# A change to a kernel

A Trainium2 kernel in raw Bass. Each change is traced through the code before it is run; then its result is given, and at the end why.

## The inputs

From the reference program:

~~~python
kernel_name = 'mk_gps_d1_gnn_r8_8b9cd9'
~~~

The reference program's inputs, by name, type and shape:

~~~text
x: float32 [6250, 512]
src: int32 [100000]
dst: int32 [100000]
L0_gnn_W_self: float32 [512, 512]
L0_gnn_W_neigh: float32 [512, 512]
L0_gnn_bias: float32 [512]
L0_gnn_gamma: float32 [512]
L0_gnn_beta: float32 [512]
L0_mix_w_qkv: float32 [1536, 512]
L0_mix_w_out: float32 [512, 512]
L0_mix_b_out: float32 [512]
L0_ffn_gate_w: float32 [8, 512]
L0_ffn_gate_b: float32 [8]
L0_ffn_sw1: float32 [2, 256, 512]
L0_ffn_sb1: float32 [2, 256]
L0_ffn_sw2: float32 [2, 512, 256]
L0_ffn_sb2: float32 [2, 512]
L0_ffn_rw1: float32 [8, 256, 512]
L0_ffn_rb1: float32 [8, 256]
L0_ffn_rw2: float32 [8, 512, 256]
L0_ffn_rb2: float32 [8, 512]
~~~

## The kernel

This version passes the check below. Parts that the changes do not touch are left out, as marked.

~~~python
from contextlib import ExitStack
import concourse.bass as bass
from concourse import mybir
ALU = mybir.AluOpType
ACT = mybir.ActivationFunctionType
AX_X = mybir.AxisListType.X
F32 = mybir.dt.float32
F16 = mybir.dt.float16
I32 = mybir.dt.int32
U32 = mybir.dt.uint32
N, D = 6250, 512
E_EDGES = 100000
T = 125
NT = N // T
G = 2
NG = NT // G
GT = G * T
KC = D // 128
SLOTS = 17
SPAN = SLOTS * 128
EPAD = E_EDGES + SPAN
EP, EC = 125, E_EDGES // 125
NE, FE = 8, 256
NS = 2
# ... lines 25 to 30 stand in the diff
SPLIT = 9
NEWTON = 3
# ... lines 33 to 36 left out
KVQ, SN, GW, W1, W2, HB, MH, KBOUND = range(8)
FFB = 4 * KC * FE
HELD = 4
OVER = NS + NE - HELD
def gps_layer_kernel(nc, x, edges, dst_flat, w_kv, w_q, w_sn, w_out, w_gate, w_1, w_2, b_1, b_2, rows, gate_b, out):
    table = nc.dram_tensor("table", [N, 2 * D], F16).ap()
    xnt = nc.dram_tensor("xnt", [NG, 128, 2 * KC * GT], F16).ap()
    x2d = nc.dram_tensor("x2d", [NG, 128, G * D], F32).ap()
# ... lines 45 to 51 stand in the diff
            return ctx.enter_context(nc.sbuf_tensor(name, shape, dt))
        names = """
            dst_in kv_in q_in sn_in wg_in ff_in0 ff_in1 small_in wout_in
            consts iota_set ident_set
            mx_done mx_turned mx_spread mx_scale w_conv_hi w_conv_lo ff_out ff_back
# ... lines 57 to 61 left out
            xt_in xg_in q_ps q_neg q_exp q_relu q_phi q_u den_ps q_den q_rec q_hat q_hi q_lo
            e_in0 e_in1 gathered_a0 gathered_a1 gathered_b0 gathered_b1 onehot0 onehot1
# ... lines 64 to 70 stand in the diff
        sem = {n: ctx.enter_context(nc.semaphore(n)) for n in names}
        def pair(name):
# ... lines 73 to 75 left out
        blocks = sb("Wff", [128, NS + NE + 1, FFB], F16)
        Wff = blocks[:, 1:NS + NE + 1]
# ... lines 78 to 84 stand in the diff
        beta_bc = sb("beta_bc", [128, D], F32)
        gateb_bc = sb("gateb_bc", [128, NE], F32)
        ident = sb("ident", [128, 128], F32)
        blk = sb("blk", [128, 128], F32)
        ones = sb("ones", [128, 1], F32)
        ones16 = sb("ones16", [128, 1], F16)
        half = sb("half", [128, 1], F32)
        tiny = sb("tiny", [128, 1], F32)
        zeros16 = sb("zeros16", [1, D], F16)
# ... lines 94 to 97 left out
        ohs = sb("ohs", [128, SLOTS * T + SLOTS * T % 2], F16)
        ohc = [sb(f"ohc{j}", [128, T], F16) for j in range(G)]
        no_nodes = ohs[:, 0:2 * NE * CAP // 128].bitcast(I32)
        after = ohs[0:T, 0:2 * 3 * 2 * NT].bitcast(F32).rearrange("p (r n) -> p r n", r=3)
        row2 = ohs[0:T, 2 * 6 * NT:2 * 6 * NT + 2 * 64].bitcast(F32).rearrange("p (r n) -> p r n", r=4)
        mx = sb("mx", [128, 24], F32)
        mg = sb("mg", [128, 8], F32)
# ... lines 105 to 118 left out
        dg = sb("dg", [T, 2, 2], F32)
# ... lines 120 to 128 left out
        chosen = sb("chosen", [T, 2, NE], F16)
        before = sb("before", [T, NE], F16)
        place = sb("place", [T, 2, NE], F32)
# ... lines 132 to 138 stand in the diff
        pos = pos_all[0:T]
        yi = [sb(f"yi{b}", [128, 4], I32) for b in range(2)]
# ... lines 141 to 144 left out
        idx = sb("idx", [128, 4], I32)
        sched2 = sb("sched2", [T, 16], I32)
        RING = SLOTS * 2 * D // 2
        region1 = sb("region1", [128, RING], F32)
        ring = [over[:, 0:2 * RING].rearrange("p (s n) -> p s n", s=SLOTS),
                region1[:, :].bitcast(F16).rearrange("p (s n) -> p s n", s=SLOTS)]
# ... lines 151 to 157 stand in the diff
            v = region[0:parts, at[0]:at[0] + words]
            at[0] += words
            assert at[0] <= region.shape[1]
            return v if dt == F32 else v.bitcast(dt)
# ... lines 162 to 174 left out
        ysb = carve(region1, 2 * D).rearrange("p (c n) -> p c n", c=2)
# ... lines 176 to 179 left out
        region2 = sb("region2", [128, 11168], F32)
# ... lines 181 to 191 left out
        d_i = first_i.bitcast(I32)
        junk = carve(region2, EC)
        n_i = junk.bitcast(I32)
        diag = carve(region2, 8, parts=8)
        largest = carve(region2, 1, parts=8)
        thr_col = carve(region2, 1)
# ... lines 198 to 203 stand in the diff
        xTg = carve(region2, 2 * KC * GT, F16).rearrange("p (s k n) -> p s k n", s=2, k=KC)
        qe = carve(region2, KC * GT).rearrange("p (k n) -> p k n", k=KC)
        hh = carve(region2, G * D)
        qr = hh[:, 0:KC * GT].rearrange("p (k n) -> p k n", k=KC)
        hh = hh[0:T, :].rearrange("p (j n) -> p j n", j=G)
        qh = carve(region2, 2 * KC * GT, F16).rearrange("p (s k n) -> p s k n", s=2, k=KC)
# ... lines 210 to 223 left out
        bank = [ctx.enter_context(nc.psum_tensor(f"bank{b}", [128, 512], F32)) for b in range(8)]
# ... lines 225 to 245 left out
        raw_sn = region2[:, 4096:8192]
        halves_sn = [slice(h * KC * D, (h + 1) * KC * D) for h in range(2)]
        wlist = [(raw_k, Wk.rearrange("p s k n -> p s (k n)"), KVQ),
# ... lines 249 to 255 stand in the diff
        edge_row = bank[2][0:1, 128:128 + NT + 2]
        def of_ff(b, h):
            lo = h * half_ff
            return Wff[:, b, lo:lo + half_ff].rearrange("p (s n) -> p s n", s=2)
        wmm = nc.tensor.matmul
# ... lines 261 to 264 left out
        def past(i):
            return not isinstance(i, int) or i > 0
        def of(eng, value):
            return value if isinstance(value, int) else eng.to_reg(value)
        block = ctx.enter_context(nc.Block())
        @block.sync
        def _(sp):
            def nodes(i):
                for j in range(G):
                    if past(i):
                        sp.wait_ge(sem["ln_out"], 2 * i + j - 1)
                    sp.dma_start(xa[j][0:T16], x[bass.ds(i * GT + j * T, T16), :]).then_inc(pair("x_in")[j], 16)
                    sp.dma_start(xa[j][T16:T], x[bass.ds(i * GT + j * T + T16, T - T16), :]).then_inc(pair("x_in")[j], 16)
# ... lines 278 to 285 left out
            sp.dma_start(raw_q, w_q).then_inc(sem["q_in"], 16)
# ... lines 287 to 293 stand in the diff
            sp.dma_start(raw_sn, w_sn).then_inc(sem["sn_in"], 16)
# ... lines 295 to 314 left out
            for n in range(OVER):
# ... lines 316 to 319 left out
                part = slice(b * FFB, (b + 1) * FFB)
# ... lines 321 to 323 left out
            def edge_steps(g, j):
# ... lines 325 to 327 left out
                lo = sp.value_load(rounds[0:1, j, bass.ds(g, 1)], min_val=0, max_val=4000)
                hi = sp.value_load(rounds[0:1, j, bass.ds(g + 1, 1)], min_val=1, max_val=4000)
                with sp.Fori(lo, hi) as r:
# ... lines 331 to 333 left out
                    off = nc.s_assert_within((first + (r - lo) * SPAN) * 2, 0, 2 * E_EDGES,
# ... lines 335 to 354 left out
                sp.dma_start(x2d[bass.ds(i, 1), :, :].rearrange("a p n -> (a p) n"), x2_all.rearrange("p j n -> p (j n)")).then_inc(sem["x2_out"], 16)
# ... lines 356 to 358 left out
                sp.dma_start(table2[bass.ds(i * G * 128, G * 128), :].rearrange("(j p) n -> p j n", j=G), tab2_all).then_inc(sem["rows2_out"], 16)
                sp.wait_ge(sem["tt_sb"], 2 * i + 2)
                sp.dma_start(x2t[bass.ds(i, 1), :, :].rearrange("a p n -> (a p) n"), tT.rearrange("p s k n -> p (s k n)")).then_inc(sem["x2t_out"], 16)
# ... lines 362 to 379 left out
            group(NG - 2, NG - 3, NG - 1, None)
# ... lines 381 to 414 stand in the diff
            def load_turned(i, b, used=True):
                if used:
                    sp.wait_ge(sem["d_f1"], 2 * i - 2)
                sp.dma_start(tTd[b].rearrange("p s k n -> p (s k n)"), x2t[bass.ds(i, 1), :, :].rearrange("a p n -> (a p) n")).then_inc(pair("dt_in")[b], 16)
            def load_x2(i, b, used=True):
                if used:
                    sp.wait_ge(sem["d_res"], 2 * i - 2)
                sp.dma_start(acc[b].rearrange("p j n -> p (j n)"), x2d[bass.ds(i, 1), :, :].rearrange("a p n -> (a p) n")).then_inc(pair("dx_in")[b], 16)
# ... lines 423 to 434 left out
        def _(pool):
            pool.memset(ident[:], 0.0).then_inc(sem["ident_set"], 1)
            pool.memset(blk[:], 0.0).then_inc(sem["ident_set"], 1)
            pool.wait_ge(sem["ident_set"], 2)
            pool.affine_select(out=ident[:], in_=ident[:], compare_op=ALU.not_equal, fill=1.0, base=0,
                               pattern=[[-1, 128]], channel_multiplier=1).then_inc(sem["ident_set"], 1)
            for h in range(2):
                pool.wait_ge(sem["ident_set"], 3 + h)
                pool.memset(blk[64 * h:64 * h + 64, 64 * h:64 * h + 64], 1.0).then_inc(sem["ident_set"], 1)
            pool.wait_ge(sem["ident_set"], 5)
            pool.iota(iota_i[:], [[1, T]], base=0, channel_multiplier=0).then_inc(sem["ident_set"], 1)
            pool.memset(tri[:], 1.0).then_inc(sem["ident_set"], 1)
# ... lines 447 to 455 stand in the diff
                    pool.dma_start(table[bass.ds(i * GT + j * T, T), :], tab[b][j]).then_inc(pair("tab_out")[j], 16)
# ... lines 457 to 488 left out
            pool.indirect_dma_start(
                out=d_i[0:NT + 1, :], out_offset=None, in_=dst_flat[0:E_EDGES].rearrange("(p c) -> p c", p=EP),
                in_offset=bass.IndirectOffsetOnAxis(ap=start_i[0:NT + 1, :].bitcast(U32), axis=0),
            ).then_inc(sem["edge_rows"], 16)
            rows_b(1, 1)
            with pool.Fori(1, (NG - 3) // 2) as m:
                for b in range(2):
# ... lines 496 to 501 stand in the diff
                lo = pool.value_load(rounds[0:1, j, bass.ds(g, 1)], min_val=0, max_val=4000)
                hi = pool.value_load(rounds[0:1, j, bass.ds(g + 1, 1)], min_val=1, max_val=4000)
                with pool.Fori(lo, hi) as r:
                    edges_in, rows_free = pool.to_reg((r + 1) * 16), pool.to_reg(r + 1)
                    pool.wait_ge(sem["consts"], 1)
                    pool.wait_ge(pair("e_in")[j], edges_in)
                    pool.wait_ge(pair("agg_half")[j], rows_free)
                    for s in range(SPLIT):
                        pool.indirect_dma_start(
                            out=ring[j][:, s, :], out_offset=None, in_=table,
                            in_offset=bass.IndirectOffsetOnAxis(ap=ebuf[j][:, 2 * s:2 * s + 1].bitcast(U32), axis=0),
                        ).then_inc(pair("gathered_a")[j], 16)
                    pool.wait_ge(sem["consts"], 1)
                    pool.wait_ge(pair("agg_ps")[j], rows_free)
                    for s in range(SPLIT, SLOTS):
                        pool.indirect_dma_start(
# ... lines 518 to 533 stand in the diff
            pool.wait_ge(sem["xt_out"], 16 * NG)
# ... lines 535 to 541 stand in the diff
            gathers(2, 1)
# ... lines 543 to 555 stand in the diff
                for c in range(2):
                    rows_free = of(pool, 2 * r - 1 + c)
                    pool.wait_ge(sem["consts"], 1)
                    if past(r):
                        pool.wait_ge(sem["ct_ps"], rows_free)
                    pool.indirect_dma_start(
                        out=tg[:, c, :], out_offset=None, in_=table2,
                        in_offset=bass.IndirectOffsetOnAxis(ap=idx[:, 2 * turn + c:2 * turn + c + 1].bitcast(U32), axis=0),
                    ).then_inc(sem["g_in"], 16)
            pool.wait_ge(sem["sched2_set"], 1)
            total = pool.value_load(sched2[0:1, NE:NE + 1], min_val=2 * NE, max_val=400)
            pool.wait_ge(sem["ix_in"], 16)
# ... lines 568 to 573 left out
                    pool.wait_ge(sem["consts"], 1)
                    pool.wait_ge(sem["ix_in"], list_in)
# ... lines 576 to 578 left out
            pool.wait_ge(sem["consts"], 1)
            pool.wait_ge(sem["y_st"], all_out)
            last_in = pool.to_reg((total + 1) // 2 * 64 + 32)
            pool.wait_ge(sem["consts"], 1)
            pool.wait_ge(sem["g_in"], last_in)
            pool.wait_ge(sem["x2_out"], 16 * NG)
            pool.wait_ge(sem["x2t_out"], 16 * NG)
            for k in range(NS):
                pool.dma_start(sb2[:, k, :], b_2[NE + k:NE + k + 1, :].partition_broadcast(T)).then_inc(sem["b2_in"], 16)
            def chosen_rows(i, b, used=True):
# ... lines 589 to 593 left out
                pool.wait_ge(sem["consts"], 1)
                pool.wait_ge(sem["yi_set"], slots_in)
                for j in range(G):
                    for k in range(2):
                        pool.indirect_dma_start(
                            out=yr[b][:, j, k, :], out_offset=None, in_=yd,
                            in_offset=bass.IndirectOffsetOnAxis(ap=yi[b][:, 2 * j + k:2 * j + k + 1].bitcast(U32), axis=0),
                        ).then_inc(pair("yg_in")[b], 16)
            pool.wait_ge(sem["pos_set"], 2)
# ... lines 603 to 609 left out
        def _(act):
# ... lines 611 to 678 left out
            act.wait_ge(sem["disp_set"], 1)
            act.dma_start(yd[MINS * CH:MAXS * CH, :].rearrange("(p r) (h n) -> p (r h) n", p=128, h=2),
                          no_nodes.bitcast(F32)[:, None, 0:D // 2].broadcast_to([128, (MAXS - MINS) * CH // 128 * 2, D // 2])).then_inc(sem["yd_zero"], 16)
# ... lines 682 to 695 left out
                        act.wait_ge(sem["rows2_out"], 16 * i)
# ... lines 697 to 703 left out
                        act.wait_ge(sem["x2t_out"], 16 * i)
                    act.activation(tT[:, :, :, both(j)], parts16(j, T), ACT.Copy).then_inc(sem["tt_sb"], 1)
            def gate(i):
                act.wait_ge(sem["gate_dve"], GATE_STEPS * i + 6)
                if past(i):
                    act.wait_ge(sem["gate_dve"], GATE_STEPS * (i - 1) + 11)
# ... lines 710 to 752 left out
            act.wait_ge(sem["agg_end"], NT)
            act.wait_ge(sem["sched2_set"], 1)
# ... lines 755 to 759 left out
            def step(e, r):
# ... lines 761 to 769 left out
                if past(r):
                    act.wait_ge(sem["cp_ps"], 2 * r + 1)
                act.activation(hTc[:, 0], gelc, ACT.Copy, scale=sg[:, HB:HB + 1]).then_inc(sem["c_hi"], 1)
            def store_rows(n):
# ... lines 774 to 780 stand in the diff
                hi = act.value_load(sched2[0:1, e + 1:e + 2], min_val=2 * e + 2, max_val=400)
                step(e, lo)
                if e:
                    store_rows(lo)
                with act.Fori(lo + 1, hi) as r:
# ... lines 786 to 808 left out
            act.wait_ge(sem["x2_out"], 16 * NG)
            act.wait_ge(sem["rows2_out"], 16 * NG)
            act.wait_ge(sem["x2t_out"], 16 * NG)
# ... lines 812 to 819 left out
        def _(pe):
            pe.wait_ge(sem["consts"], 8)
            pe.wait_ge(sem["ident_set"], 6)
            pe.wait_ge(sem["disp_set"], 4)
# ... lines 824 to 834 left out
            def turn(i, b):
# ... lines 836 to 917 left out
            for p in range(KC):
                last = wmm(bank[1][:, p:p + 1], kacc[:, 128 * p:128 * p + 128], ones[0:T, :], start=True, stop=True, skip_group_check=True)
# ... lines 920 to 922 left out
            for p in range(KC):
                c = slice(128 * p, 128 * p + 128)
# ... lines 925 to 945 stand in the diff
                            pe.wait_ge(pair("gathered_b")[j], (r + 1) * (16 * (SLOTS - SPLIT)))
                        for part in range(2):
                            last = wmm(bank[6][0:T, :], oh[j][:, s, :], ring[j][:, s, part * D:(part + 1) * D],
                                       start=False, stop=False, skip_group_check=True)
                            if s == SPLIT and part == 0:
                                last.then_inc(pair("ring_in")[j], 1)
                        if s == SPLIT - 1:
                            last.then_inc(pair("agg_half")[j], 1)
                    last.then_inc(pair("agg_ps")[j], 1)
                wmm(bank[6][0:T, 0:1], zeros16[0:1, 0:T], zeros16[0:1, 0:1], start=False, stop=True, skip_group_check=True).then_inc(sem["agg_end"], 1)
# ... lines 956 to 973 left out
                pe.wait_ge(sem["gate_dve"], GATE_STEPS * i + 9)
# ... lines 975 to 981 left out
            def group(i, prev, nxt):
# ... lines 983 to 995 left out
                    pe.wait_ge(sem["gate_dve"], GATE_STEPS * (prev - 1) + 12)
# ... lines 997 to 1001 left out
                for j in range(G):
# ... lines 1003 to 1013 left out
                    if j == 0:
                        if prev is not None:
                            turn_normalised(prev)
                            pe.wait_ge(sem["tt_sb"], 2 * prev + 2)
                        for c in range(2):
                            pe.wait_ge(sem["q_u"], 4 * i + 2 * c + 2)
                            for k in range(2):
# ... lines 1021 to 1027 stand in the diff
                pe.wait_ge(sem["mh_done"], 1)
                pe.wait_ge(sem["q_hi"], 2 * i + 2)
# ... lines 1030 to 1049 left out
                group(i, i - 1, i + 1)
            group(NG - 1, NG - 2, None)
# ... lines 1052 to 1060 stand in the diff
                pe.nop().then_inc(sem["rows_landed"], 1)
                if past(r):
                    pe.wait_ge(sem["ct_act"], r)
                    pe.wait_ge(sem["ct_dve"], r)
                for c in range(2):
                    for part in range(2):
# ... lines 1067 to 1082 left out
            def project(e, n):
                pe.wait_ge(sem["c_hi"], n)
                pe.wait_ge(sem["c_lo"], n)
                for j in range(2):
                    pe.wait_ge(sem["y_sb"], 2 * n + j)
                    for c in range(2):
                        m = slice(128 * j, 128 * j + 128)
# ... lines 1090 to 1092 left out
            turn_rows(0)
            for e in range(NE):
# ... lines 1095 to 1101 stand in the diff
                    project(e - 1, lo)
                with pe.Fori(lo + 1, hi) as r:
# ... lines 1104 to 1155 left out
        def _(dve):
            tt, ts, stt = dve.tensor_tensor, dve.tensor_scalar, dve.scalar_tensor_tensor
            for t, v in ((ones, 1.0), (ones16, 1.0), (half, -0.5), (tiny, 1e-8), (zeros16, 0.0), (ones16w, 1.0), (mx, 0.0), (before, 0.0)):
                dve.memset(t[:], v).then_inc(sem["consts"], 1)
            dve.memset(no_nodes, 0).then_inc(sem["disp_set"], 1)
            dve.memset(pos_all[:], 0).then_inc(sem["pos_set"], 1)
            dve.wait_ge(sem["pos_set"], 1)
            for n, loaded in enumerate(("kv_in", "q_in")):
                dve.wait_ge(sem[loaded], 16)
                dve.tensor_reduce(mx[:, n:n + 1], wlist[n][0], AX_X, ALU.max, apply_absolute_value=True).then_inc(sem["mx_done"], 1)
            dve.wait_ge(sem["mx_done"], 2)
            dve.tensor_reduce(mg[:, KVQ:KVQ + 1], mx[:, 0:2], AX_X, ALU.max).then_inc(sem["mx_done"], 1)
            dve.wait_ge(sem["ident_set"], 6)
            dve.tensor_copy(iota_f[:], iota_i[:]).then_inc(sem["iota_set"], 1)
            dve.wait_ge(sem["iota_set"], 1)
            dve.tensor_copy(iota_e[:], iota_f[:, 0:NE]).then_inc(sem["iota_set"], 1)
            dve.wait_ge(sem["iota_set"], 2)
            ts(eoff[:], iota_e[:], float(CAP), None, ALU.mult).then_inc(sem["disp_set"], 1)
            dve.wait_ge(sem["ident_set"], 9)
            dve.tensor_copy(ident16[:], ident[:]).then_inc(sem["disp_set"], 1)
            dve.tensor_copy(tri16[:], tri[:]).then_inc(sem["disp_set"], 1)
# ... lines 1177 to 1183 stand in the diff
                dve.tensor_reduce(largest[0:cols, :], bank[b][0:cols, 0:128], AX_X, ALU.max).then_inc(sem["mx_done"], 1)
                dve.wait_ge(sem["mx_done"], (4, 20, 21)[n - 1])
                ts(diag[0:cols, 0:cols], ident[0:cols, 0:cols], largest[0:cols, :], None, ALU.mult).then_inc(sem["mx_spread"], 1)
# ... lines 1187 to 1190 left out
            def scales(cols, sm, n):
                ts(ma[:, cols], ma[:, cols], 2.0 ** -40, None, ALU.max).then_inc(sm, 1)
                dve.wait_ge(sm, n + 1)
                ts(mp[:, cols].bitcast(I32), ma[:, cols].bitcast(I32), 0x7F800000, None, ALU.bitwise_and).then_inc(sm, 1)
                dve.wait_ge(sm, n + 2)
                ts(sg[:, cols].bitcast(I32), mp[:, cols].bitcast(I32), -1.0, float((127 + 14 + 127) << 23), ALU.mult, ALU.add).then_inc(sm, 1)
# ... lines 1197 to 1205 left out
                    dve.wait_ge(sem["consts"], 1)
# ... lines 1207 to 1211 left out
            def normal(i, src, ready, done, f):
                base = NORM_STEPS * i
# ... lines 1214 to 1218 left out
                    dve.wait_ge(sem["consts"], 1)
# ... lines 1220 to 1259 left out
            def rows_b(i):
# ... lines 1261 to 1267 left out
                if i == MAX_AT:
                    dve.wait_ge(sem["mx_done"], 17)
                    for grp in (W1, W2):
                        dve.tensor_reduce(mg[:, grp:grp + 1], of_halves[:, grp - W1, :], AX_X, ALU.max).then_inc(sem["mx_done"], 1)
                if i == CONV0 + 4:
                    dve.wait_ge(sem["wout_in"], 32)
                    tt(beta_bc[0:T, :], beta_bc[0:T, :], Mf[0:T, 0, :], ALU.add).then_inc(sem["beta_set"], 1)
# ... lines 1275 to 1278 left out
                    low_ff(i - 1 - CONV0, 1)
                if i == 1:
# ... lines 1281 to 1287 stand in the diff
                    edge_count()
                    dve.wait_ge(sem["ff_in0"], 32 * first_ff)
                if ABS0 <= i < ABS0 + NS + NE:
# ... lines 1291 to 1293 left out
                    dve.tensor_reduce(of_halves[:, :, b], raw_ff[b], AX_X, ALU.max, apply_absolute_value=True).then_inc(sem["mx_done"], 1)
# ... lines 1295 to 1326 left out
                dve.wait_ge(sem["iota_set"], 4)
# ... lines 1328 to 1404 left out
            def onehots(g, j):
                t = 2 * g + j
                made_in = pair("onehot")[j]
                lo = dve.value_load(rounds[0:1, j, bass.ds(g, 1)], min_val=0, max_val=4000)
                hi = dve.value_load(rounds[0:1, j, bass.ds(g + 1, 1)], min_val=1, max_val=4000)
                value = of(dve, 4 + t)
                dve.wait_ge(sem["consts"], 1)
                dve.wait_ge(sem["iota_set"], value)
                with dve.Fori(lo, hi) as r:
                    dve.wait_ge(pair("e_in")[j], (r + 1) * 16)
                    dve.wait_ge(pair("agg_ps")[j], r + 1)
                    tt(oh[j], iota_f[:, None, :].broadcast_to([128, SLOTS, T]),
                       ebuf[j][:, 1:2 * SLOTS:2][:, :, None].broadcast_to([128, SLOTS, T]), ALU.is_equal).then_inc(made_in, 1)
                    dve.wait_ge(made_in, 6 * r + 1)
                    with nc.allow_low_precision("counts of at most 17 are whole numbers in float16"):
                        tt(halves, oh[j][:, 0:8, :], oh[j][:, 8:16, :], ALU.add).then_inc(made_in, 1)
                        for n, left in enumerate((4, 2, 1)):
                            made = of(dve, 6 * r + 2 + n)
                            dve.wait_ge(sem["consts"], 1)
                            dve.wait_ge(made_in, made)
                            tt(halves[:, 0:left, :], halves[:, 0:left, :], halves[:, left:2 * left, :], ALU.add).then_inc(made_in, 1)
                        made = of(dve, 6 * r + 5)
                        dve.wait_ge(sem["consts"], 1)
                        dve.wait_ge(made_in, made)
                        tt(ohc[j][:], halves[:, 0, :], oh[j][:, SLOTS - 1, :], ALU.add).then_inc(made_in, 1)
# ... lines 1430 to 1439 stand in the diff
            dve.wait_ge(sem["ctx_ps"], 2 * NG + 1)
            dve.wait_ge(sem["beta_set"], 1)
            for b in range(2, KC):
                ts(Mf[:, b, :], bank[4 + b][:, :], sv[:, S_CX:S_CX + 1], None, ALU.mult).then_inc(sem["cx_sb"], 1)
            dve.wait_ge(sem["ksum_ps"], 1)
            ts(ksum[:], bank[1][:, 0:KC], 1e-30, None, ALU.max).then_inc(sem["ksum_sb"], 1)
            dve.wait_ge(sem["ksum_sb"], 1)
# ... lines 1447 to 1456 stand in the diff
               ALU.mult).then_inc(sem["ctx_sb"], 1)
            for p in range(KC):
                dve.wait_ge(sem["m_ps"], p + 1)
                ts(Mf[:, p, :], bank[2 + p][:, :], kinv[:, p:p + 1], None, ALU.mult).then_inc(sem["mf_set"], 1)
            dve.wait_ge(sem["mf_set"], KC)
            dve.tensor_reduce(mg[:, MH:MH + 1], Mf.rearrange("p k n -> p (k n)"), AX_X, ALU.max,
                              apply_absolute_value=True).then_inc(sem["mf_max"], 1)
# ... lines 1464 to 1468 left out
            scales(slice(MH, MH + 1), sem["mh_scale"], 0)
# ... lines 1470 to 1474 left out
            dve.memset(x2_all[96:128], 0.0).then_inc(sem["x2_pad"], 1)
            dve.memset(tab2_all[96:128], 0.0).then_inc(sem["x2_pad"], 1)
            dve.wait_ge(sem["x2_pad"], 2)
# ... lines 1478 to 1481 left out
            def gate(i):
                done, base = sem["gate_dve"], GATE_STEPS * i
# ... lines 1484 to 1487 left out
                dve.wait_ge(sem["consts"], 1)
# ... lines 1489 to 1492 left out
                dve.wait_ge(sem["consts"], 1)
# ... lines 1494 to 1502 left out
                dve.wait_ge(done, base + 8)
                tt(chosen[:], choice[:, :, 0, :], choice[:, :, 1, :], ALU.add).then_inc(done, 1)
                dve.wait_ge(sem["gate_exp"], 4 * i + 4)
                dve.reciprocal(gs[:, :, 2:3], gs[:, :, 1:2]).then_inc(done, 1)
                dve.wait_ge(done, base + 10)
                tt(wk[:, bass.ds(2 * i, 2), :], ew[:], gs[:, :, 2:3].broadcast_to([T, G, 2]), ALU.mult).then_inc(done, 1)
            def places(i):
                done, base = sem["gate_dve"], GATE_STEPS * i
                dve.wait_ge(sem["pos_ps"], i + 1)
                tt(place[:], bank[3][0:T, 0:16].rearrange("p (j e) -> p j e", j=G),
                   eoff[0:T, None, :].broadcast_to([T, G, NE]), ALU.add).then_inc(done, 1)
                dve.wait_ge(done, base + 12)
                tt(placed[:], choice[:], place[:, :, None, :].broadcast_to([T, G, 2, NE]), ALU.mult).then_inc(done, 1)
# ... lines 1516 to 1530 stand in the diff
                    dve.wait_ge(sem["q_ps"], 2 * i + c + 1)
                    if past(i):
                        dve.wait_ge(sem["q_lo"], 2 * i)
                        dve.wait_ge(sem["q_hi"], 2 * i)
                    ts(qe[:, cc, :], two(4 + c), sv[:, S_Q:S_Q + 1], 0.0, ALU.mult, ALU.min).then_inc(sem["q_neg"], 1)
                for j in range(G):
                    dve.wait_ge(sem["mt_hi"], 2 * i + j + 1)
                    tt(mT[:, 1, :, both(j)], four(2 + j), mT[:, 0, :, both(j)], ALU.subtract).then_inc(sem["mt_lo"], 1)
                for c in range(2):
# ... lines 1540 to 1542 left out
                    tt(qe[:, cc, :], qe[:, cc, :], qr[:, cc, :], ALU.add).then_inc(sem["q_phi"], 1)
# ... lines 1544 to 1579 left out
                        dve.wait_ge(sem["x2_out"], 16 * i)
# ... lines 1581 to 1602 left out
            stepped = sem["cnt_step"]
            dve.wait_ge(sem["agg_end"], NT)
            dve.wait_ge(sem["cnt_ps"], 1)
# ... lines 1606 to 1610 left out
            dve.wait_ge(sem["gate_dve"], GATE_STEPS * NG)
# ... lines 1612 to 1617 left out
            for e in range(1, NE):
                dve.wait_ge(stepped, n)
                ts(P1, P0, float(e * CAP), SH[:, e - 1:e], ALU.is_ge, ALU.mult).then_inc(stepped, 1)
                dve.wait_ge(stepped, n + 1)
                tt(P2, P2, P1, ALU.add).then_inc(stepped, 1)
                n += 2
            a, b, d = KA, KB, 1
            while d < NE + 1:
                dve.wait_ge(stepped, n)
                dve.tensor_copy(b[:, 0:d], a[:, 0:d]).then_inc(stepped, 1)
                tt(b[:, d:NE + 1], a[:, d:NE + 1], a[:, 0:NE + 1 - d], ALU.add).then_inc(stepped, 1)
                a, b, d, n = b, a, 2 * d, n + 2
# ... lines 1630 to 1635 stand in the diff
            def turned_rows(r):
                dve.wait_ge(sem["ct_ps"], 2 * r + 2)
                if past(r):
                    dve.wait_ge(sem["ch_ps"], r)
                dve.tensor_copy(tTc[:, :, :, 128:256], parts16(3, 128)).then_inc(sem["ct_dve"], 1)
            def made(e, n):
                for j in range(2):
                    dve.wait_ge(sem["cp_ps"], 2 * n + j)
                    dve.wait_ge(sem["y_st"], n * 16)
                    stt(ysb[:, j, :], bank[4 + j][:, :], sv[:, S_W2:S_W2 + 1], b2bc[:, e, :], ALU.mult, ALU.add).then_inc(sem["y_sb"], 1)
# ... lines 1646 to 1649 left out
            for e in range(NE):
                lo = dve.value_load(sched2[0:1, e:e + 1], min_val=2 * e, max_val=400) if e else 0
# ... lines 1652 to 1664 left out
            def combine(i, b):
# ... lines 1666 to 1673 left out
                for k in range(2):
                    for j in range(G):
                        if k:
                            dve.wait_ge(sem["d_y"], 4 * i + j + 1)
                        stt(x2b[:, j, :], yr[b][0:T, j, k, :], wcur[b][:, 2 * j + k:2 * j + k + 1], x2b[:, j, :], ALU.mult, ALU.add).then_inc(sem["d_y"], 1)
                for j in range(G):
# ... lines 1680 to 1683 left out
                    stt(res[b][0:T, j, :], bank[2 + 2 * b + j][0:T, :], sv[0:T, S_W2:S_W2 + 1], x2b[:, j, :], ALU.mult, ALU.add).then_inc(sem["d_res"], 1)
            combine(0, 0)
            combine(1, 1)
            with dve.Fori(1, NG // 2) as m:
# ... lines 1688 to 1694 stand in the diff
    import concourse.bacc as bacc
    from concourse.bass_utils import run_bass_kernel_spmd
# ... lines 1697 to 1729 left out
~~~

## The check

Each version is built for the chip and then run in the instruction-level simulator with its race detector on. The run must end, and the outputs must be finite and agree with the reference within bounds. A version can fail by a data race, a semaphore race, a deadlock, NaN or inf, wrong values, a read of memory that it has not written, or a refusal by the build. The simulator fills memory that was never written with NaN and refuses most reads of bytes that still belong to an earlier tile.

## Change 1, to the kernel above

~~~diff
--- before.py
+++ after.py
@@ -25,6 +25,7 @@
 FC = (NS + NE) * FE // 128
 CH = 256
 CAP = -(-N // CH) * CH
+COLS = NE * CAP // 128
 MINS = -(-2 * N // CH)
 MAXS = 2 * N // CH + 2 * NE
 T16 = T // 16 * 16
@@ -45,7 +46,6 @@
     table2 = nc.dram_tensor("table2", [NT * 128, 2 * D], F16).ap()
     x2t = nc.dram_tensor("x2t", [NG, 128, 2 * KC * GT], F16).ap()
     ffd = nc.dram_tensor("ffd", [128, OVER * FFB], F16).ap()
-    slots = nc.dram_tensor("slots", [NE * CAP, 1], I32).ap()
     yd = nc.dram_tensor("yd", [MAXS * CH, D], F32).ap()
     with ExitStack() as ctx:
         def sb(name, shape, dt):
@@ -64,7 +64,7 @@
             deg_step ring_in0 ring_in1 agg_half0 agg_half1 agg_ps0 agg_ps1 agg_end mean_sb
             mt_ps mt_hi mt_lo h_ps h_sb h_step h_gam h_res att_ps x2_sb z_step
             tn_sb tn_hi tn_lo tt_ps tt_sb gate_ps gate_dve gate_exp pos_ps
-            rows2_out x2t_out x2_out scat slots_out yd_zero disp_set pos_set x2_pad cnt_ps cnt_step sched2_set
+            rows2_out x2t_out x2_out slot_oh slot_ps idx_set yd_zero disp_set pos_set x2_pad cnt_ps cnt_step sched2_set
             b2_in ix_in g_in ix_taken rows_landed ct_ps ct_act ct_dve ch_ps c_gelu c_hi c_lo cp_ps y_sb y_st
             sb2_sum dt_in0 dt_in1 dx_in0 dx_in1 yi_set yg_in0 yg_in1 d_f1 d_gelu d_hi d_lo d_f2 d_y d_res d_out0 d_out1
         """.split()
@@ -78,7 +78,6 @@
         Mh = blocks[:, 0].rearrange("p (s k n) -> p s k n", s=2, k=KC)
         over = Wff[:, HELD:].rearrange("p b n -> p (b n)")
         Wg = sb("Wg", [128, 2, KC, NE], F16)
-        wgf = sb("wgf", [128, KC * NE], F32)
         b1 = sb("b1", [128, FC], F32)
         bias_bc = sb("bias_bc", [128, D], F32)
         gamma_bc = sb("gamma_bc", [128, D], F32)
@@ -132,7 +131,12 @@
         placed = sb("placed", [T, 2, 2, NE], F32)
         posf = sb("posf", [T, 2, 2], F32)
         posi = sb("posi", [T, 2, 2], I32)
-        tok = sb("tok", [T, 2], I32)
+        posc = sb("posc", [T, 2, 2], F32)
+        posr = sb("posr", [T, 2, 2], F32)
+        tok = sb("tok", [128, 2], I32)
+        own = sb("own", [128, 1], F32)
+        tile_row = sb("tile_row", [128, 2], F32)
+        counted = sb("counted", [T, 1], F32)
         eoff = sb("eoff", [128, NE], F32)
         wk = sb("wk", [T, NT, 2], F32)
         pos_all = sb("pos_all", [128, NT, 2], I32)
@@ -151,7 +155,14 @@
         oh = [held[:, 0:SLOTS * T].rearrange("p (s n) -> p s n", s=SLOTS)
               for held in (over[:, 2 * RING:2 * RING + SLOTS * T + SLOTS * T % 2], ohs)]
         halves = over[:, OVER * FFB - SLOTS // 2 * T:].rearrange("p (s n) -> p s n", s=SLOTS // 2)
-        assert 2 * RING + SLOTS * T <= (OVER - 1) * FFB <= OVER * FFB - SLOTS // 2 * T
+        spare = 2 * RING + SLOTS * T + SLOTS * T % 2
+        iota_c = over[0:T, spare:spare + COLS]
+        slot_c = over[0:T, spare + COLS:spare + 5 * COLS].rearrange("p (j k n) -> p j k n", j=G, k=2)
+        slot_p = over[0:T, spare + 5 * COLS:spare + 5 * COLS + 8 * 128].rearrange("p (j k v n) -> p j k v n", j=G, k=2, v=2)
+        assert spare + 5 * COLS + 8 * 128 <= OVER * FFB - SLOTS // 2 * T
+        idx_all = ohs[:, 1200:1200 + 2 * COLS].bitcast(I32)
+        iota_n = ohs[:, 0:2 * COLS].bitcast(I32)
+        assert 2 * 6 * NT + 2 * 4 * 64 <= 1200 and 1200 + 2 * COLS <= SLOTS * T
         at = [0]
         def carve(region, n, dt=F32, parts=128):
             words = n if dt == F32 else n // 2
@@ -198,6 +209,7 @@
         start_row = carve(region2, 2)
         start_i = carve(region2, 1).bitcast(I32)
         start_n = carve(region2, 1)
+        wgf = carve(region2, KC * NE)
         all_ones = tri[0:8, :]
         at[0] = 0
         xg = carve(region2, G * D, parts=T).rearrange("p (j n) -> p j n", j=G)
@@ -249,7 +261,7 @@
                  (raw_q, Wq[:].rearrange("p s k n -> p s (k n)"), KVQ),
                  (raw_sn[:, halves_sn[0]], Wsn[:].rearrange("p s k n -> p s (k n)")[:, :, halves_sn[0]], SN),
                  (raw_sn[:, halves_sn[1]], Wsn[:].rearrange("p s k n -> p s (k n)")[:, :, halves_sn[1]], SN),
-                 (wgf[:], Wg[:].rearrange("p s k n -> p s (k n)"), GW)]
+                 (wgf, Wg[:].rearrange("p s k n -> p s (k n)"), GW)]
         NW = len(wlist)
         ABS0, MAX_AT, SN_AT, CONV0 = 2, 12, 13, 14
         edge_col = bank[2][0:NT + 1, 128:129]
@@ -287,7 +299,7 @@
             nodes(0)
             sp.dma_start(d_i[0:EP, :], dst_flat[0:E_EDGES].rearrange("(p c) -> p c", p=EP)).then_inc(sem["dst_in"], 16)
             sp.dma_start(n_i[0:EP, :], dst_flat[1:E_EDGES + 1].rearrange("(p c) -> p c", p=EP)).then_inc(sem["dst_in"], 16)
-            sp.dma_start(wgf[:], w_gate).then_inc(sem["wg_in"], 16)
+            sp.dma_start(wgf, w_gate).then_inc(sem["wg_in"], 16)
             for b in range(2):
                 load_ff(b)
             nodes(1)
@@ -381,34 +393,40 @@
             store_normalised(NG - 2)
             for b in range(OVER):
                 sp.wait_ge(sem["agg_end"], NT if b == OVER - 1 else NT - 1)
+                if b == OVER - 2:
+                    break
                 part = slice(b * FFB, (b + 1) * FFB)
                 sp.dma_start(over[:, part], ffd[:, part]).then_inc(sem["ff_back"], 16)
             store_x2(NG - 1)
             store_normalised(NG - 1)
             sp.wait_ge(sem["agg_end"], NT)
+            sp.wait_ge(sem["slot_ps"], NG)
+            part = slice((OVER - 2) * FFB, OVER * FFB)
+            sp.dma_start(over[:, part], ffd[:, part]).then_inc(sem["ff_back"], 16)
+            sp.wait_ge(sem["agg_end"], NT)
             sp.wait_ge(sem["sched2_set"], 1)
-            sp.wait_ge(sem["scat"], 64 * NG)
+            sp.wait_ge(sem["idx_set"], 1)
             for e in range(NE):
                 lo = sp.value_load(sched2[0:1, e:e + 1], min_val=2 * e, max_val=400) if e else 0
                 hi = sp.value_load(sched2[0:1, e + 1:e + 2], min_val=2 * e + 2, max_val=400)
                 if e == 0:
-                    sp.dma_start(idx[:, 0:2], slots[0:CH, :].rearrange("(p c) o -> p (c o)", p=128)).then_inc(sem["ix_in"], 16)
+                    sp.dma_start(idx[:, 0:2], idx_all[:, 0:2]).then_inc(sem["ix_in"], 16)
                 with sp.Fori(lo if e else 1, hi) as r:
                     taken, landed = sp.to_reg(r), sp.to_reg(r + 1)
                     sp.wait_ge(sem["sched2_set"], 1)
                     sp.wait_ge(sem["ix_taken"], taken)
                     sp.wait_ge(sem["rows_landed"], landed)
-                    off = nc.s_assert_within((r - lo) * CH + e * CAP, e * CAP, (e + 1) * CAP - CH,
+                    off = nc.s_assert_within((r - lo) * 2 + e * (CAP // 128), e * (CAP // 128), (e + 1) * (CAP // 128) - 2,
                                               skip_runtime_bounds_check_because="an expert has tokens / CH steps, rounded up")
                     turn = nc.s_assert_within((r & 1) * 2, 0, 2, skip_runtime_bounds_check_because="r & 1 is 0 or 1")
-                    sp.dma_start(idx[:, bass.ds(turn, 2)], slots[bass.ds(off, CH), :].rearrange("(p c) o -> p (c o)", p=128)).then_inc(sem["ix_in"], 16)
+                    sp.dma_start(idx[:, bass.ds(turn, 2)], idx_all[:, bass.ds(off, 2)]).then_inc(sem["ix_in"], 16)
             for n in range(2):
                 taken, landed = sp.to_reg(hi + n), sp.to_reg(hi + n + 1)
                 sp.wait_ge(sem["sched2_set"], 1)
                 sp.wait_ge(sem["ix_taken"], taken)
                 sp.wait_ge(sem["rows_landed"], landed)
                 turn = nc.s_assert_within((hi + n & 1) * 2, 0, 2, skip_runtime_bounds_check_because="r & 1 is 0 or 1")
-                sp.dma_start(idx[:, bass.ds(turn, 2)], slots[0:CH, :].rearrange("(p c) o -> p (c o)", p=128)).then_inc(sem["ix_in"], 16)
+                sp.dma_start(idx[:, bass.ds(turn, 2)], idx_all[:, 0:2]).then_inc(sem["ix_in"], 16)
             sp.wait_ge(sem["x2_out"], 16 * NG)
             sp.wait_ge(sem["rows2_out"], 16 * NG)
             sp.wait_ge(sem["x2t_out"], 16 * NG)
@@ -447,9 +465,7 @@
             pool.wait_ge(sem["ident_set"], 7)
             pool.affine_select(out=tri[:], in_=tri[:], compare_op=ALU.is_ge, fill=0.0, base=-1,
                                pattern=[[1, 128]], channel_multiplier=-1).then_inc(sem["ident_set"], 1)
-            pool.iota(tok[:], [[128, 2]], base=-G * 128, channel_multiplier=1).then_inc(sem["ident_set"], 1)
-            pool.wait_ge(sem["disp_set"], 1)
-            pool.dma_start(slots.rearrange("(p c) o -> p (c o)", p=128), no_nodes).then_inc(sem["slots_out"], 16)
+            pool.iota(tok[:], [[128, 2]], base=0, channel_multiplier=1).then_inc(sem["ident_set"], 1)
             def tabs(i, b):
                 for j in range(G):
                     pool.wait_ge(sem["xn_lo"], 2 * i + j + 1)
@@ -496,6 +512,8 @@
                     rows_b(2 * m + b, b)
             rows_b(NG - 3, 0)
             rows_b(NG - 2, 1, False)
+            pool.wait_ge(sem["yd_zero"], 16)
+            pool.iota(iota_n, [[1, COLS]], base=0, channel_multiplier=0).then_inc(sem["ident_set"], 1)
             for j in range(G):
                 pool.wait_ge(pair("tab_out")[j], 16 * NG)
             def gathers(g, j):
@@ -518,16 +536,6 @@
                             out=ring[j][:, s, :], out_offset=None, in_=table,
                             in_offset=bass.IndirectOffsetOnAxis(ap=ebuf[j][:, 2 * s:2 * s + 1].bitcast(U32), axis=0),
                         ).then_inc(pair("gathered_b")[j], 16)
-            def dispatch(i):
-                placed_in = of(pool, GATE_STEPS * i + 17)
-                pool.wait_ge(sem["consts"], 1)
-                pool.wait_ge(sem["gate_dve"], placed_in)
-                for j in range(G):
-                    for k in range(2):
-                        pool.indirect_dma_start(
-                            out=slots, out_offset=bass.IndirectOffsetOnAxis(ap=posi[:, j, k:k + 1].bitcast(U32), axis=0),
-                            in_=tok[:, j:j + 1], in_offset=None,
-                        ).then_inc(sem["scat"], 16)
             pool.wait_ge(sem["sched_set"], 1)
             pool.wait_ge(sem["ff_out"], 16 * OVER)
             gathers(0, 0)
@@ -535,7 +543,6 @@
             pool.wait_ge(sem["ctx_ps"], 2 * NG + 1)
             pool.wait_ge(sem["ksum_ps"], 1)
             gathers(0, 1)
-            pool.wait_ge(sem["slots_out"], 16)
             gathers(1, 0)
             gathers(1, 1)
             gathers(2, 0)
@@ -543,13 +550,9 @@
             with pool.Fori(2, NG - 1) as i:
                 gathers(i + 1, 0)
                 gathers(i + 1, 1)
-                dispatch(i - 2)
-            dispatch(NG - 3)
             pool.wait_ge(sem["agg_end"], NT)
             for e in range(NE):
                 pool.dma_start(b2bc[:, e, :], b_2[e:e + 1, :].partition_broadcast(128)).then_inc(sem["b2_in"], 16)
-            dispatch(NG - 2)
-            dispatch(NG - 1)
             pool.wait_ge(sem["agg_end"], NT)
             pool.wait_ge(sem["rows2_out"], 16 * NG)
             def rows_of(r, turn):
@@ -774,7 +777,7 @@
                 act.wait_ge(sem["y_sb"], 2 * n + 3)
                 off = nc.s_assert_within((n - 1) * CH, 0, (MAXS - 1) * CH,
                                           skip_runtime_bounds_check_because="there are no more than MAXS steps")
-                act.dma_start(yd[bass.ds(off, CH), :].rearrange("(p c) n -> p c n", p=128), ysb).then_inc(sem["y_st"], 16)
+                act.dma_start(yd[bass.ds(off, CH), :].rearrange("(c p) n -> p c n", p=128), ysb).then_inc(sem["y_st"], 16)
             turned_rows(0)
             for e in range(NE):
                 lo = act.value_load(sched2[0:1, e:e + 1], min_val=2 * e, max_val=400) if e else 0
@@ -925,21 +928,30 @@
                 for k in range(KC):
                     last = wmm(bank[0][:, c], Wv[:, k, c], Mf[:, k, c], start=(k == 0), stop=(k == KC - 1), skip_group_check=True)
             last.then_inc(sem["cs_ps"], 1)
+            wmm(bank[7][:, :], zeros16[0:1, 0:128], zeros16[0:1, :], start=True, stop=False, skip_group_check=True)
             pe.wait_ge(sem["ctx_sb"], 1)
             pe.wait_ge(sem["wout_in"], 32)
             for p in range(KC):
                 wmm(bank[2 + p][:, :], ctxT[:, p, :], WoutT[:, p, :], start=True, stop=True).then_inc(sem["m_ps"], 1)
-            def aggregate(g, j):
+            def slot_list(i):
+                pe.wait_ge(sem["slot_oh"], 12 * i + 12)
+                for j in range(G):
+                    for k in range(2):
+                        for v in range(2):
+                            last = wmm(bank[7][:, 0:COLS], slot_p[:, j, k, v, :], slot_c[:, j, k, :], start=False, stop=False, skip_group_check=True)
+                last.then_inc(sem["slot_ps"], 1)
+            def aggregate(g, j, listed=None):
                 t = 2 * g + j
                 lo = pe.value_load(rounds[0:1, j, bass.ds(g, 1)], min_val=0, max_val=4000)
                 hi = pe.value_load(rounds[0:1, j, bass.ds(g + 1, 1)], min_val=1, max_val=4000)
                 if past(t):
                     pe.wait_ge(sem["mean_sb"], t)
                 wmm(bank[6][0:T, :], zeros16[0:1, 0:T], zeros16[0:1, :], start=True, stop=False, skip_group_check=True)
-                wmm(bank[7][0:T, 0:1], zeros16[0:1, 0:T], zeros16[0:1, 0:1], start=True, stop=False, skip_group_check=True)
+                if listed is not None:
+                    slot_list(listed)
                 with pe.Fori(lo, hi) as r:
                     pe.wait_ge(pair("onehot")[j], 6 * r + 6)
-                    wmm(bank[7][0:T, 0:1], ohc[j][:], ones16[:], start=False, stop=False, skip_group_check=True)
+                    wmm(bank[7][0:T, COLS:COLS + 1], ohc[j][:], ones16[:], start=False, stop=False, skip_group_check=True)
                     pe.wait_ge(pair("gathered_a")[j], (r + 1) * (16 * SPLIT))
                     for s in range(SLOTS):
                         if s == SPLIT:
@@ -1021,7 +1033,9 @@
                                 last = wmm(two(c)[:, k, :], blk[:], qe[:, 2 * c + k, :], start=True, stop=True)
                             last.then_inc(sem["den_ps"], 1)
                         if nxt is not None:
-                            aggregate(nxt, 0)
+                            aggregate(nxt, 0, prev - 1 if prev is not None and past(prev) else None)
+                        else:
+                            slot_list(prev - 1)
                         if prev is not None:
                             pe.wait_ge(sem["mt_lo"], 2 * i + 2)
                             gate(prev)
@@ -1052,9 +1066,11 @@
             turn_normalised(NG - 1)
             pe.wait_ge(sem["gate_dve"], GATE_STEPS * (NG - 2) + 12)
             gate(NG - 1)
+            slot_list(NG - 2)
             places(NG - 1)
             pe.wait_ge(sem["gate_dve"], GATE_STEPS * NG)
             wmm(bank[2][0:T, 0:NE], ones16w[0:T, 0:T], before[:], start=True, stop=True).then_inc(sem["cnt_ps"], 1)
+            slot_list(NG - 1)
             pe.wait_ge(sem["sched2_set"], 1)
             def turn_rows(r):
                 pe.wait_ge(sem["g_in"], (r + 1) * 32)
@@ -1095,7 +1111,7 @@
                 lo = pe.value_load(sched2[0:1, e:e + 1], min_val=2 * e, max_val=400) if e else 0
                 hi = pe.value_load(sched2[0:1, e + 1:e + 2], min_val=2 * e + 2, max_val=400)
                 if e == HELD:
-                    pe.wait_ge(sem["ff_back"], 16 * OVER)
+                    pe.wait_ge(sem["ff_back"], 16 * (OVER - 1))
                 hidden(e, lo)
                 turn_rows(lo + 1)
                 if e:
@@ -1177,7 +1193,7 @@
             dve.wait_ge(sem["disp_set"], 4)
             dve.memset(all_ones, 1.0).then_inc(sem["disp_set"], 1)
             ts(thr[:, 0:NT + 1], iota_f[:, 0:NT + 1], float(T), None, ALU.mult).then_inc(sem["iota_set"], 1)
-            ts(thr_col[0:T, :], tok[:, 0:1], float(G * 128), float(T), ALU.add, ALU.mult).then_inc(sem["iota_set"], 1)
+            ts(thr_col[:, :], tok[:, 0:1], float(T), None, ALU.mult).then_inc(sem["iota_set"], 1)
             def spread(n):
                 dve.wait_ge(sem["mx_turned"], 2 * n - 1)
                 b, c0, cols = ((2, KVQ, 1), (2, SN, 5), (1, MH, 1))[n - 1]
@@ -1281,7 +1297,7 @@
                     dve.wait_ge(sem["sn_in"], 32)
                     dve.tensor_reduce(mg[:, SN:SN + 1], raw_sn, AX_X, ALU.max, apply_absolute_value=True).then_inc(sem["mx_done"], 1)
                     dve.wait_ge(sem["wg_in"], 16)
-                    dve.tensor_reduce(mg[:, GW:GW + 1], wgf[:], AX_X, ALU.max, apply_absolute_value=True).then_inc(sem["mx_done"], 1)
+                    dve.tensor_reduce(mg[:, GW:GW + 1], wgf, AX_X, ALU.max, apply_absolute_value=True).then_inc(sem["mx_done"], 1)
                     dve.wait_ge(sem["small_in"], 80)
                     dve.tensor_reduce(mg[:, HB:HB + 1], b1[:], AX_X, ALU.max, apply_absolute_value=True).then_inc(sem["mx_done"], 1)
                 if i == ABS0:
@@ -1430,10 +1446,11 @@
                 ts(iota_f[:], iota_f[:], float(T), None, ALU.add).then_inc(sem["iota_set"], 1)
             def means(g, j):
                 dve.wait_ge(sem["agg_end"], 2 * g + j + 1)
-                ts(dg[:, j, 0:1], bank[7][0:T, 0:1], 1.0, None, ALU.max).then_inc(sem["deg_step"], 1)
-                dve.wait_ge(sem["deg_step"], 4 * g + 2 * j + 1)
+                stt(dg[:, j, 0:1], bank[7][0:T, COLS:COLS + 1], counted[:], ones[0:T, :], ALU.subtract, ALU.max).then_inc(sem["deg_step"], 1)
+                dve.tensor_copy(counted[:], bank[7][0:T, COLS:COLS + 1]).then_inc(sem["deg_step"], 1)
+                dve.wait_ge(sem["deg_step"], 6 * g + 3 * j + 2)
                 dve.reciprocal(dg[:, j, 1:2], dg[:, j, 0:1]).then_inc(sem["deg_step"], 1)
-                dve.wait_ge(sem["deg_step"], 4 * g + 2 * j + 2)
+                dve.wait_ge(sem["deg_step"], 6 * g + 3 * j + 3)
                 if past(g):
                     dve.wait_ge(sem["mt_ps"], 2 * g)
                 ts(mean[:, j, :], bank[6][0:T, :], dg[:, j, 1:2], None, ALU.mult).then_inc(sem["mean_sb"], 1)
@@ -1447,10 +1464,16 @@
             dve.reciprocal(kinv[:], ksum[:]).then_inc(sem["ksum_sb"], 1)
             dve.wait_ge(sem["ksum_sb"], 2)
             dve.wait_ge(sem["disp_set"], 5)
-            dve.wait_ge(sem["slots_out"], 16)
             dve.wait_ge(sem["yd_zero"], 16)
             dve.wait_ge(sem["ff_out"], 16 * OVER)
             dve.wait_ge(sem["sched_set"], 1)
+            dve.tensor_copy(own[:], tok[:, 0:1]).then_inc(sem["disp_set"], 1)
+            dve.memset(counted[:], 0.0).then_inc(sem["disp_set"], 1)
+            dve.memset(tile_row[:, 0:1], 0.0).then_inc(sem["disp_set"], 1)
+            dve.memset(tile_row[:, 1:2], 128.0).then_inc(sem["disp_set"], 1)
+            dve.wait_ge(sem["ident_set"], 10)
+            dve.tensor_copy(iota_c, iota_n[0:T, :]).then_inc(sem["disp_set"], 1)
+            dve.wait_ge(sem["disp_set"], 10)
             onehots(0, 0)
             dve.wait_ge(sem["cs_ps"], 1)
             tt(ctxT, bank[0][:, :].rearrange("p (k n) -> p k n", k=KC), blk[:, None, :].broadcast_to([128, KC, 128]),
@@ -1516,15 +1539,24 @@
                 dve.wait_ge(done, base + 13)
                 dve.tensor_reduce(posf[:], placed[:], AX_X, ALU.add).then_inc(done, 1)
                 dve.wait_ge(done, base + 14)
+                ts(posi[:], posf[:], 1.0 / 128, -0.5 + 1.0 / 256, ALU.mult, ALU.add).then_inc(done, 1)
+                dve.tensor_copy(pos[:, bass.ds(2 * i, 2), :], posf[:]).then_inc(done, 1)
+                tt(before[:], before[:], chosen[:, 0, :], ALU.add).then_inc(done, 1)
+                dve.wait_ge(done, base + 17)
+                dve.tensor_copy(posc[:], posi[:]).then_inc(done, 1)
+                tt(before[:], before[:], chosen[:, 1, :], ALU.add).then_inc(done, 1)
+                dve.wait_ge(done, base + 18)
+                stt(posr[:], posc[:], -128.0, posf[:], ALU.mult, ALU.add).then_inc(done, 1)
+                dve.wait_ge(done, base + 20)
                 if past(i):
-                    dve.wait_ge(sem["scat"], 64 * i)
-                dve.tensor_copy(posi[:], posf[:]).then_inc(done, 1)
-                dve.tensor_copy(pos[:, bass.ds(2 * i, 2), :], posf[:]).then_inc(done, 1)
-                ts(tok[:], tok[:], G * 128, None, ALU.add).then_inc(done, 1)
-                tt(before[:], before[:], chosen[:, 0, :], ALU.add).then_inc(done, 1)
-                dve.wait_ge(done, base + 18)
-                tt(before[:], before[:], chosen[:, 1, :], ALU.add).then_inc(done, 1)
-                assert GATE_STEPS == 19
+                    dve.wait_ge(sem["slot_ps"], i)
+                for j in range(G):
+                    for k in range(2):
+                        ts(slot_c[:, j, k, :], iota_c, posc[:, j, k:k + 1], None, ALU.is_equal).then_inc(sem["slot_oh"], 1)
+                        ts(slot_p[:, j, k, 0, :], iota_c[:, 0:128], posr[:, j, k:k + 1], own[0:T, :], ALU.is_equal, ALU.mult).then_inc(sem["slot_oh"], 1)
+                        ts(slot_p[:, j, k, 1, :], iota_c[:, 0:128], posr[:, j, k:k + 1], tile_row[0:T, j:j + 1], ALU.is_equal, ALU.mult).then_inc(sem["slot_oh"], 1)
+                ts(tile_row[:], tile_row[:], G * 128.0, None, ALU.add).then_inc(done, 1)
+                assert GATE_STEPS == 21
             def group(i, prev, nxt):
                 for c in range(2):
                     cc = slice(2 * c, 2 * c + 2)
@@ -1630,6 +1662,8 @@
             dve.wait_ge(stepped, n)
             dve.tensor_copy(pos[:].rearrange("p t k -> p (t k)"), P2).then_inc(sem["pos_set"], 1)
             dve.tensor_copy(sched2[:, 0:NE + 1], a[:, 0:NE + 1]).then_inc(sem["sched2_set"], 1)
+            dve.wait_ge(sem["slot_ps"], NG)
+            dve.tensor_copy(idx_all, bank[7][:, 0:COLS]).then_inc(sem["idx_set"], 1)
             dve.wait_ge(sem["agg_end"], NT)
             dve.wait_ge(sem["b2_in"], 16 * NE)
             dve.wait_ge(sem["sched2_set"], 1)
@@ -1688,7 +1722,7 @@
                 for b in range(2):
                     combine(2 * m + b, b)
             combine(NG - 1, 0)
-GATE_STEPS = 19
+GATE_STEPS = 21
 NORM_STEPS = 6 + 3 * NEWTON
 def kernel(**inputs):
     import numpy as np
~~~

### Trace

1. Hunks in order.
- `COLS` = 8·6400/128 = 400.
- DRAM `slots` removed. Semaphores `scat`, `slots_out` give way to `slot_oh`, `slot_ps`, `idx_set`.
- `wgf` moves from its own tensor into `region2`.
- New `posc`, `posr`, `own`, `tile_row`, `counted`; `tok` becomes [128,2].
- `iota_c`, `slot_c`, `slot_p` are views in `over`; `idx_all`, `iota_n` are views in `ohs`.
- SP: `ff_back` reload regrouped; `idx` is loaded from `idx_all`.
- Pool: `tok` base 0, new iota, `dispatch` removed.
- ACT: `yd` stored as "(c p)".
- PE: bank 7 zeroed once, `slot_list` added, degree moved to column 400, `ff_back` wait changed.
- DVE: `thr_col`, `means` with `counted`, new set-up, new `places`, `idx_all` copy, `GATE_STEPS` 21.

2. Layout. FFB = 4096, so `over` has 24576 halves. 2·RING = 17408 and `spare` = 17408+2126 = 19534.
- `iota_c` is 19534..19934, `slot_c` ..21534, `slot_p` ..22558.
- `halves` starts at 23576, so the first assertion holds. The second holds too: 600+512 ≤ 1200 and 2000 ≤ 2125.
- The carves ahead of `wgf` are left out, so its offset cannot be formed. SBUF growth is a few dozen bytes.

3. Reload of `over`. b = 0..3 cover 0..16384 after `agg_end` 49; b = 4 breaks.
- One DMA covers 16384..24576 after `agg_end` 50 and `slot_ps` 25.
- `slot_ps` 25 follows `slot_oh` 300, which follows the last read of `iota_c`.
- Five DMAs give 80 = 16·(OVER−1), the value PE waits for.

4. Set-up counts.
- `ident_set`: memsets 1, 2, select 3, memsets 4, 5, iota 6, `tri` 7, select 8, `tok` 9, new iota 10. DVE waits 10 before reading `iota_n`.
- Can the iota overwrite `no_nodes` while ACT's DMA reads it? `pool.wait_ge(sem["yd_zero"], 16)` stands in front.
- `disp_set`: 5 old plus 5 new = 10, waited before `onehots(0, 0)`, so `oh[1]` overwrites `iota_n` only after the copy.
- `iota_c` is written after `ff_out` 96.
- The removed `slots_out` and `scat` waits guarded only `slots`, `posi` and `tok`, whose DMA readers are gone.

5. Bank 7 across engines. The Trainium skill, PSUM — Partial Sum Buffer, states that two engines in one bank and quadrant collide even on different columns. Does `slot_list` overlap the read in `means`?
- In `aggregate` it comes after `mean_sb` ≥ t. `mean_sb` follows the `deg_step` waits, so both reads of column 400 are complete.
- In the last group it follows `q_u`. DVE has waited `mt_hi` for both j earlier in its group; the `q_u` line itself is left out.
- The zeroing matmul follows the matmuls on all of `Mf`; their `cx_sb` wait is left out.
- `start=True` over 128×512 sets every written-bit, so later matmuls add onto zero.
- The `idx_all` copy waits `slot_ps` 25 and `agg_end` 50, and PE's next work waits `g_in`, downstream of `idx_set`.

6. Counts and progress. `places` increments: `place` 12, `placed` 13, `posf` 14, `posi` 15, `pos` 16, `before` 17, `posc` 18, `before` 19, `posr` 20, `tile_row` 21. This matches 21.
- The waits 12, 13, 14, 17, 18 and 20 cover each read-after-write.
- PE lists: group 1 has prev = 0, none. Group 2 lists 0, group 12 lists 10, group 23 lists 21, group 24 lists 22, the tail lists 23 and 24. Total 25.
- DVE `places(i)` needs `slot_ps` ≥ i, that is list i−1, whose own wait needs only `places(i−1)`. The tail wait of 525 needs list 23, already issued. No cycle is printed.

7. Values. For pos = 128c+r the cast input is c + r/128 − 0.496.
- r = 0 gives c−0.496 and r = 127 gives c+0.496; both round to c under round-to-nearest. The Trainium skill does not say how the cast rounds.
- `iota_c` ≤ 399, `own` ≤ 127 and `tile_row` up to 6272 (multiples of 128) are exact in float16.
- Slot (r, c) receives partition + 128·tile, a `table2` row; empty slots stay 0.
- A step takes two columns, slot = column·128+p, and the "(c p)" store matches.
- The cumulative degree is at most 100000, exact in fp32. `thr_col` = p·125 as before.

8. Operands. The `stt` in `means` has one PSUM tensor, one SBUF tensor and one pointer scalar. The paired pointer scalars in `places` are both F32. The matmul is [125,128]ᵀ×[125,400] in float16 and fits one bank. All are legal.

9. Neighbours on DVE, `means(0,0)`:
`stt(dg[:, j, 0:1], bank[7][...], counted[:], ...)` reads `counted`.
`dve.tensor_copy(counted[:], bank[7][...])` writes it as the very next instruction.
- The wait `deg_step` 6g+3j+2 comes after both, not between them. What orders the write after the read?
- Only queue position. The Trainium skill, VectorE: DVE Perf Modes, states that an instruction starts after all earlier Vector instructions finish only when it is held, and otherwise starts earlier.
- Both start in quadrant 0 in each memory, and the scalar starts with the other SBUF input, so the printed pair gives no hold.
- That page measures stale data for read-after-write only; this pair is write-after-read.
- The kernel treats that case as needing a wait elsewhere. In the `P1` loop, `dve.wait_ge(stepped, n)` from the second trip on guards only the rewrite of `P1` after `tt` reads it, since the wait n+1 already covers `P2`.
- Here the equivalent wait, 6g+3j+1, is absent. The two accesses to `counted` are unordered on every trip, first at g = 0, j = 0.

10. The same shape appears in `places`. The twelfth `ts` reads `tile_row[0:T, 1:2]` and increments `slot_oh`. Then `ts(tile_row[:], tile_row[:], G * 128.0, ...)` rewrites it with no wait on `slot_oh` 12i+12. This is met later, at `places(0)`.

11. Weighing. Counts, layout, cross-engine orders and values close on printed lines. The rounding, the `wgf` offset and total space stay open. Two write-after-read pairs on DVE have no semaphore between them on any schedule, and the `counted` pair in `means(0,0)` runs first. The forecast is a data race there. If the detector accepts same-engine write-after-read, the printed lines point to a pass.

Verdict before the run: it fails with a data race (chance of passing: 36 in 100).

### Result

The version failed with a data race.

~~~text
RaceCondition: Single-core race (core 0)
WRITE(counted) without proper synchronization with prior op READ(counted) which is DVE instruction #495, but this WRITE is only synchronized with DVE instructions through #493.
Prior Instruction I-9580 : DVE TensorScalarPtr wait:S[agg_end]>=1 out=[dt.float32@dg_set:[[4, 125], [1, 1]]] in=[dt.float32@bank7_set+400:[[512, 125], [1, 1]], dt.float32@counted_set:[[1, 125], [1, 1]], dt.float32@ones_set:[[1, 125], [1, 1]]] op0=AluOpType.subtract reverse0=False op1=AluOpType.max reverse1=False apply_transpose=False is_tensor_scalar_addr=False is_scalar_tensor_tensor=True is_tensor_tensor_scan=False negate_second_output=False  update:S[deg_step]++1
Current Instruction I-9581 : DVE TensorCopy out=[dt.float32@counted_set:[[1, 125], [1, 1]]] in=[dt.float32@bank7_set+400:[[512, 125], [1, 1]]]  update:S[deg_step]++1
~~~

## Trying a fix

Step 9 found it: I-9580 is the `stt` reading `counted`, DVE instruction #495; I-9581 is the `tensor_copy` overwriting it, synchronized only through #493. The repair needs the wait 6g+3j+1 between them. Step 10's `tile_row` pair needs `slot_oh` 12i+12, which also guards `posc` and `posr`.

~~~diff
--- before.py
+++ after.py
@@ -1448,4 +1448,5 @@
                 dve.wait_ge(sem["agg_end"], 2 * g + j + 1)
                 stt(dg[:, j, 0:1], bank[7][0:T, COLS:COLS + 1], counted[:], ones[0:T, :], ALU.subtract, ALU.max).then_inc(sem["deg_step"], 1)
+                dve.wait_ge(sem["deg_step"], 6 * g + 3 * j + 1)
                 dve.tensor_copy(counted[:], bank[7][0:T, COLS:COLS + 1]).then_inc(sem["deg_step"], 1)
                 dve.wait_ge(sem["deg_step"], 6 * g + 3 * j + 2)
@@ -1556,4 +1557,5 @@
                         ts(slot_p[:, j, k, 0, :], iota_c[:, 0:128], posr[:, j, k:k + 1], own[0:T, :], ALU.is_equal, ALU.mult).then_inc(sem["slot_oh"], 1)
                         ts(slot_p[:, j, k, 1, :], iota_c[:, 0:128], posr[:, j, k:k + 1], tile_row[0:T, j:j + 1], ALU.is_equal, ALU.mult).then_inc(sem["slot_oh"], 1)
+                dve.wait_ge(sem["slot_oh"], 12 * i + 12)
                 ts(tile_row[:], tile_row[:], G * 128.0, None, ALU.add).then_inc(done, 1)
                 assert GATE_STEPS == 21
~~~

The `stt` is increment 6g+3j+1 of `deg_step`, so its read ends before the copy writes. The twelve `ts` make `slot_oh` 12i+12, so every read of `tile_row`, `posc` and `posr` ends before a rewrite. Both waits follow their own engine's increments, so neither can deadlock, and no count or space changes. The cast's rounding, left-out users of bank 7 and the place of `wgf` were hidden by the early stop and remain the risk. Chance of passing: 77 in 100.

The patched version passed the check.

The pass confirms that the wait before the `counted` copy closes the reported race, and it clears the rest of the check; the patched version was not run on a chip. The patch cures the fault and keeps the whole change. No run tested the `tile_row` wait alone, so its need is not proven.

## Why change 1 failed

The deciding rule comes from the message: a write after a read by two VectorE compute instructions needs a wait or an explicit drain between them, and queue order does not count. Before the change no wait was needed here, because `counted` did not exist: `start=True` cleared the degree for each tile, and nothing was carried over.

Harm on a chip is not settled. The Trainium skill, VectorE: DVE Perf Modes, says an instruction that is not held starts before earlier ones finish, but it measures stale data only for reads after writes.

The trace in hindsight. The message settles step 11's doubt: the checker refuses this VectorE write after read, which no wait orders.

Step 4 is false in "guarded only `slots`, `posi` and `tok`": `slots_out` also kept `onehots` from overwriting `no_nodes`, the source of the removed DMA.

Steps 2, 5 and 6 rested partly on left-out lines (the `wgf` offset, `q_u`, `cx_sb`, group 1's call), and step 7 on assumed rounding. The pass of the patched version bears these out for the simulator only.

To carry over. When one VectorE instruction reads a value and a later one rewrites it, check that a wait that can pass only after the reader has finished stands before the rewrite. It may be on the reader's own increment or on one that follows from it; a wait placed after both orders nothing between them.
